# A change to a kernel

A Trainium2 kernel in Tile for eight cores. Each change is traced through the code before it is run; then its result is given, and at the end why.

## The inputs

From the reference program:

~~~python
kernel_name = 'mk_xattn_ffn_d1_seqx_r8_fc46c3'
~~~

The reference program's inputs, by name, type and shape, before any split over the cores:

~~~text
x: bfloat16 [32, 56, 512]
ctx_4096: bfloat16 [32, 1500, 512]
L0_xattn_Wq: bfloat16 [1536, 512]
L0_xattn_Wk: bfloat16 [384, 512]
L0_xattn_Wv: bfloat16 [384, 512]
L0_xattn_Wo: bfloat16 [512, 1536]
L0_ffn_W_gate: bfloat16 [512, 8]
L0_ffn_b_gate: bfloat16 [8]
L0_ffn_W_e: bfloat16 [8, 512, 512]
L0_ffn_b_e: bfloat16 [8, 512]
~~~

## The kernel

This version passes the check below.

~~~python
import concourse.bass as bass
import concourse.masks as masks
from concourse import mybir
F32 = mybir.dt.float32
BF = mybir.dt.bfloat16
I32 = mybir.dt.int32
ACT = mybir.ActivationFunctionType
ALU = mybir.AluOpType
AX = mybir.AxisListType
B = 4
YW = 528
LQ = 56
CTXL = 1500
S = 1556
NT = 13
TS = 128
D = 512
SCALE = 96.0 ** -0.5
CH = [(0, 384), (384, 768), (768, 1152), (1152, 1556)]
CH0 = [(0, 192), (192, 384), (384, 768), (768, 1152), (1152, 1556)]
FC = [(0, 256), (256, 512)]
PARTS = [(0, 12), (12, 24), (24, 36), (36, 47)]
PARTS0 = [(0, 6), (6, 12), (12, 24), (24, 36), (36, 47)]
SAFE_LO = 1e-12
SAFE_HI = 1e18
def input_shard_spec():
    ax = ("core_a", "core_b", "hbm")
    return {"x": (ax, None, None), "ctx_4096": (ax, None, None)}
def kernel(tc, ins, outs):
    nc = tc.nc
    PE = mybir.EngineType.PE
    out = outs[0]
    x_d = ins["x"][:, :, :].flatten_outer_dims()
    ctx_d = ins["ctx_4096"]
    with (
        tc.sbuf_pool(name="const", bufs=1) as cp,
        tc.sbuf_pool(name="work", bufs=2) as wp,
        tc.psum_pool(name="mm", bufs=3) as mmp,
        tc.psum_pool(name="sp", bufs=3) as spp,
        tc.psum_pool(name="op", bufs=1) as opp,
        tc.manual_schedule(),
    ):
        def mm_tile(name):
            return mmp.tile([128, 512], F32, name=name, tag="mm")
        nc.scalar.preload_act_table_set("natural_log_exp_and_others")
        We = cp.tile([128, 8, 4, D], BF, name="We")
        nc.vector.memset(We[:, 0, 0, :], 0.0)
        idf = cp.tile([128, 128], F32, name="idf")
        masks.make_identity(nc, idf[:])
        idb = cp.tile([128, 128], BF, name="idb")
        nc.vector.tensor_copy(idb[:], idf[:])
        ones = cp.tile([97, 128], F32, name="ones")
        nc.vector.memset(ones[:], 1.0)
        onesb = cp.tile([112, 128], BF, name="onesb")
        nc.vector.memset(onesb[:], 0.0)
        nc.vector.memset(onesb[0:1, :], 1.0)
        pw = mm_tile("pw")
        for _ in range(7):
            nc.tensor.matmul(pw[:], We[:, 0, 0, 0:128], We[:, 0, 0, :], start=True, stop=True)
        def load_raw(src_rows, dst, b0, b1):
            for i in range(4):
                nc.sync.dma_start(
                    out=dst[32 * i : 32 * i + 32, b0:b1, :],
                    in_=src_rows[32 * b0 : 32 * b1, 128 * i : 128 * (i + 1)].rearrange("(k s) c -> s k c", s=32),
                )
        raws = {}
        def raw_tile():
            return wp.tile([128, 48, 128], BF, name="raw")
        def new_ctx(b):
            raws[b] = raw_tile()
            nc.gpsimd.memset(raws[b][:, 46, :], 0.0)
        def load_ctx(b, parts):
            r = raws[b]
            src = ctx_d[b]
            for (b0, b1) in parts:
                load_raw(src, r, b0, min(b1, 46))
                if b1 == 47:
                    for i in range(4):
                        nc.sync.dma_start(out=r[32 * i : 32 * i + 28, 46, :], in_=src[1472:1500, 128 * i : 128 * (i + 1)])
            return r
        rawkv = raw_tile()
        wkn = rawkv[:, 0:12, :].rearrange("p (j k) c -> p j (k c)", j=3)
        wvn = rawkv[:, 12:24, :].rearrange("p (j k) c -> p j (k c)", j=3)
        wk_d = ins["L0_xattn_Wk"]
        nc.sync.dma_start(out=wkn[0:96], in_=wk_d[0:288, :].rearrange("(j p) d -> p j d", p=96))
        nc.sync.dma_start(out=wkn[96:128], in_=wk_d[288:384, :].rearrange("(j p) d -> p j d", p=32))
        new_ctx(0)
        load_ctx(0, PARTS0[0:1])
        nc.sync.dma_start(out=wvn, in_=ins["L0_xattn_Wv"][:, :].rearrange("(j p) d -> p j d", p=128))
        load_ctx(0, PARTS0[1:2])
        xs = cp.tile([112, 2, D], BF, name="xs")
        for p in range(2):
            nc.sync.dma_start(out=xs[:, p, :], in_=x_d[112 * p : 112 * (p + 1), :])
        load_ctx(0, PARTS0[2:3])
        load_ctx(0, PARTS0[3:4])
        load_ctx(0, PARTS0[4:5])
        WkT = cp.tile([128, 4, 384], BF, name="WkT")
        WvT = cp.tile([128, 4, 384], BF, name="WvT")
        WqT = cp.tile([128, 2, 3, 4, 4, 32], F32, name="WqT", tag="wq_be")
        def w_perm(src, k0, eng):
            dst = rawkv[:, k0 : k0 + 12, :].rearrange("p (j k) c -> p j (k c)", j=3)
            for j in range(3):
                o = dst[:, j, :].rearrange("p (h e i c) -> p i h e c", h=2, e=2, i=4)
                a = src[:, j, :].rearrange("p (i h c e) -> p i h e c", i=4, h=2, e=2)
                for h in range(2):
                    oh = o[:, :, h]
                    ah = a[:, :, h]
                    if eng[j] == "act":
                        nc.scalar.activation(oh, ah, ACT.Copy)
                    else:
                        getattr(nc, eng[j]).tensor_copy(oh, ah)
            return dst
        def w_transpose(src, dst, j, eng="act", tile=None):
            pw = (tile or mm_tile)("pw")
            pb = pw[:].bitcast(BF)[:, 0:512].rearrange("p (k r) -> p k r", k=4)
            for k in range(4):
                nc.tensor.transpose(pb[:, k, :], src[:, j, 128 * k : 128 * (k + 1)], idb[:])
            if eng == "act":
                nc.scalar.activation(dst[:, :, 128 * j : 128 * (j + 1)], pb, ACT.Copy)
            else:
                nc.vector.tensor_copy(dst[:, :, 128 * j : 128 * (j + 1)], pb)
        CTs = [cp.tile([128, 2, 1568], F32, name=f"CT{k}") for k in range(2)]
        def ct_bf(b):
            return CTs[b % 2][:].bitcast(BF).rearrange("p h (s e) -> p h s e", e=2)
        def transpose_ctx(b, b0, b1):
            rf = raws[b][:].bitcast(F32)
            CT = CTs[b % 2]
            for h in range(2):
                nc.vector.transpose(
                    CT[:, h, 32 * b0 : 32 * b1].rearrange("p (k s) -> p k s", s=32),
                    rf[:, b0:b1, 32 * h : 32 * h + 32],
                )
        def lat_copy(b):
            nc.vector.tensor_copy(CTs[b % 2][:, :, 1500:1556], XT[:, :, LQ * b : LQ * (b + 1)])
        eps = cp.tile([128, 1], F32, name="eps")
        nc.vector.memset(eps[:], 1e-5)
        lnt = {}
        def ln_stats(key, srcs):
            mv = lnt[key] = wp.tile([112, 2, 2], F32, name="mv")
            for k, src in enumerate(srcs):
                st = wp.tile([112, 6], F32, name="st")
                nc.vector.bn_stats(st[:], src)
                nc.vector.bn_aggr(mv[:, k], st[:])
        def ln_rs(key, n):
            mv = lnt[key]
            nc.scalar.activation(mv[:, 0:n, 1], mv[:, 0:n, 1], ACT.Ln, bias=eps[0:112, 0:1])
            nc.scalar.activation(mv[:, 0:n, 1], mv[:, 0:n, 1], ACT.Exp, scale=-0.5)
        def ln_apply(key, k, dst, src):
            mv = lnt[key]
            nc.vector.tensor_scalar(dst, src, mv[:, k, 0:1], mv[:, k, 1:2], op0=ALU.subtract, op1=ALU.mult)
        xp = cp.tile([112, 2, D], BF, name="xp")
        XT = cp.tile([128, 2, 224], F32, name="XT")
        xpf = xp[:].bitcast(F32)
        def x_ln_apply():
            for p in range(2):
                ln_apply(
                    "x", p,
                    xp[:, p, :].rearrange("p (h i w) -> p i h w", h=2, i=4),
                    xs[:, p, :].rearrange("p (i h w) -> p i h w", i=4, h=2),
                )
        def x_transpose():
            for h in range(2):
                pt = sp_tile("pt")
                for p in range(2):
                    nc.tensor.transpose(pt[:, 112 * p : 112 * (p + 1)], xpf[:, p, 128 * h : 128 * (h + 1)], idf[0:112, 0:112])
                nc.vector.tensor_copy(XT[:, h, :], pt[:, 0:224])
        xtb = XT[:].bitcast(BF).rearrange("p h (s e) -> p h s e", e=2)
        KT = cp.tile([96, 4, 13 * TS], BF, name="KT")
        nc.gpsimd.memset(KT[:, :, S : 13 * TS], 0.0)
        XL = cp.tile([128, 2, TS], F32, name="XL")
        nc.gpsimd.memset(XL[:], 0.0)
        P12 = cp.tile([TS, 2, 448], BF, name="P12")
        nc.gpsimd.memset(P12[:], 0.0)
        def p12_clear(b):
            nc.gpsimd.memset(P12[32 * b : 32 * b + 20], 0.0)
        wqb = WqT[:].rearrange("p h j g r c -> p h (j g r c)").bitcast(BF).rearrange("p h (s e) -> p h s e", e=2)
        def k_group(b, cc, j):
            c0, c1 = cc
            n = c1 - c0
            cb = ct_bf(b)
            pk = mm_tile("pk")
            for i in range(4):
                nc.tensor.matmul(
                    pk[:, 0:n], WkT[:, i, 128 * j : 128 * (j + 1)], cb[:, i // 2, c0:c1, i % 2],
                    start=i == 0, stop=i == 3,
                )
            nc.vector.tensor_copy(KT[0:96, j, c0:c1], pk[0:96, 0:n])
            nc.scalar.activation(KT[32 * j : 32 * j + 32, 3, c0:c1], pk[96:128, 0:n], ACT.Copy)
        QT = cp.tile([96, 4, B, 4, LQ], BF, name="QT")
        def q_group(j, g):
            pq = mm_tile("pq")
            col = (j * 4 + g) * 128
            for i in range(4):
                nc.tensor.matmul(
                    pq[:, 0:224], wqb[:, i // 2, col : col + 128, i % 2], xtb[:, i // 2, :, i % 2],
                    start=i == 0, stop=i == 3,
                )
            pv = pq[:, 0:224].rearrange("p (b q) -> p b q", b=B)
            nc.vector.tensor_copy(QT[0:96, j, :, g, :], pv[0:96])
            nc.scalar.activation(QT[32 * j : 32 * j + 32, 3, :, g, :], pv[96:128], ACT.Copy)
        V = [cp.tile([TS, 4, 97], BF, name=f"V{t}") for t in range(NT)]
        for t in range(NT - 1):
            nc.gpsimd.memset(V[t][:, :, 96:97], 1.0)
        nc.gpsimd.memset(V[NT - 1][:, :, 96:97], 0.0)
        for b in range(B):
            nc.gpsimd.memset(V[NT - 1][32 * b : 32 * b + 20, :, 96:97], 1.0)
        def xl_copy():
            nc.gpsimd.tensor_copy(
                XL[:].rearrange("p h (b r) -> p h b r", b=B)[:, :, :, 0:20],
                XT[:].rearrange("p h (b q) -> p h b q", b=B)[:, :, :, 36:56],
            )
        def v_group(b, t, act=False, tile=None):
            if t < NT - 1:
                src = ct_bf(b)[:, :, TS * t : TS * (t + 1)]
            else:
                src = XL[:].bitcast(BF).rearrange("p h (s e) -> p h s e", e=2)
            pv = (tile or mm_tile)("pv")
            for i in range(4):
                nc.tensor.matmul(pv[:, 0:384], src[:, i // 2, :, i % 2], WvT[:, i, :], start=i == 0, stop=i == 3)
            ps = pv[:, 0:384].rearrange("p (k d) -> p k d", k=4)
            if act:
                nc.scalar.activation(V[t][:, :, 0:96], ps, ACT.Copy)
            else:
                nc.vector.tensor_copy(V[t][:, :, 0:96], ps)
        def sp_tile(name):
            return spp.tile([128, 512], F32, name=name, tag="ps")
        def s_half(b, t, pr, negm=None):
            last = t == NT - 1
            s0 = 1536 - 32 * b if last else TS * t
            rows = slice(32 * b, 32 * b + 20) if last else slice(0, TS)
            P = P12[:, pr, :] if last else wp.tile([TS, 448], BF, name="P", bufs=6)[:]
            ps = sp_tile("ps")
            for u in range(2):
                kv = 2 * pr + u
                o = ps[:, 224 * u : 224 * (u + 1)]
                nc.tensor.matmul(
                    o, KT[0:96, kv, s0 : s0 + TS], QT[0:96, kv, b].rearrange("p g q -> p (g q)"),
                    start=True, stop=negm is None, skip_group_check=True,
                )
                if negm is not None:
                    nc.tensor.matmul(o, onesb[0:1, 0:TS], negm[0:1, kv, :], start=False, stop=True, skip_group_check=True)
            nc.scalar.activation(P[rows, :], ps[rows, 0:448], ACT.Exp, scale=SCALE)
            return P
        def av_half(t, pr, P, O, hook=iter(())):
            for u in range(2):
                nc.tensor.matmul(
                    O[pr][0:97, 224 * u : 224 * u + 224], V[t][:, 2 * pr + u, :], P[:, 224 * u : 224 * u + 224],
                    start=(t == 0 and u == 0), stop=t == NT - 1, skip_group_check=True,
                )
                next(hook, None)
        OT = [cp.tile([128, 12, 2, LQ], BF, name=f"OT{p}") for p in range(2)]
        nrm = {}
        def o_norm_start():
            R = wp.tile([97, 2, 448], F32, name="R", bufs=1)
            nrm["ln"] = R
            nrm["R"] = R[0:96]
            nrm["l"] = wp.tile([97, 2, 448], F32, name="l", bufs=1)
        def o_norm_ln(O, a):
            nc.scalar.activation(nrm["ln"][96:97, a], O[a][96:97, 0:448], ACT.Ln)
        def o_norm_exp(a):
            ln = nrm["ln"]
            nc.scalar.activation(ln[96:97, a], ln[96:97, a], ACT.Exp, scale=-1.0)
        lst = cp.tile([97, 2, 2 * B], F32, name="lst")
        def o_norm_l(b, O, a):
            k = 2 * b + a
            nc.scalar.activation(nrm["l"][96:97, a], O[a][96:97, 0:448], ACT.Copy, accum_out=lst[96:97, 0, k : k + 1])
        def o_bc_pool(a):
            nc.gpsimd.partition_broadcast(nrm["R"][:, a, :], nrm["ln"][96:97, a], channels=96)
        def o_bc_pe(O, a):
            nc.vector.tensor_copy(nrm["R"][:, a, :], O[a][0:96, 0:448])
            nrm["P"] = sp_tile("pr")
            nc.tensor.matmul(nrm["P"][0:96, 0:448], ones[96:97, 0:96].bitcast(mybir.dt.float32r), nrm["ln"][96:97, a].bitcast(mybir.dt.float32r), start=True, stop=True)
        def o_norm_mul(b, O, a, pe=False):
            Oa = nrm["R"][:, a, :] if pe else O[a][0:96, 0:448]
            R = nrm["P"][0:96, 0:448] if pe else nrm["R"][:, a, :]
            dst = OT[b // 2][:, 6 * a : 6 * a + 6, b % 2, :].rearrange("p (k j) q -> p k j q", k=2)
            Oa = Oa.rearrange("p (k g q) -> p k g q", k=2, q=LQ)
            R = R.rearrange("p (k g q) -> p k g q", k=2, q=LQ)
            nc.vector.tensor_tensor(dst[0:96], Oa[:, :, 0:3], R[:, :, 0:3], op=ALU.mult)
            for j in range(3):
                js = slice(32 * j, 32 * j + 32)
                nc.vector.tensor_tensor(dst[96:128, :, j], Oa[js, :, 3], R[js, :, 3], op=ALU.mult)
        def o_norm_stats(b, a):
            k = 2 * b + a
            nc.vector.tensor_reduce(lst[96:97, 1, k : k + 1], nrm["l"][96:97, a], axis=AX.X, op=ALU.min)
        WoT = cp.tile([128, 12, D], BF, name="WoT")
        Wgb = cp.tile([128, 4, 8], BF, name="Wgb")
        bg = cp.tile([112, 8], BF, name="bg")
        small = {}
        ros = {}
        def load_wo(n0, n1):
            src = ins["L0_xattn_Wo"][:, :].rearrange("(n s) (h i c) -> i n s h c", s=32, i=3, c=32)
            for n in range(n0, n1):
                ros[n] = wp.tile([128, 4, 4, 32], BF, name="ro", bufs=8)
                for i in range(3):
                    nc.sync.dma_start(out=ros[n][32 * i : 32 * i + 32].rearrange("p k g c -> p (k g) c"), in_=src[i, n])
                nc.sync.dma_start(
                    out=ros[n][96:128, :, 0:3, :].rearrange("p k g c -> p k (g c)"),
                    in_=ins["L0_xattn_Wo"][32 * n : 32 * n + 32, :].rearrange("s (k f) -> s k f", k=4)[:, :, 288:384],
                )
        def wo_transpose(n):
            nc.vector.transpose(
                WoT[:, :, 32 * n : 32 * n + 32].rearrange("p (k j) s -> p k j s", k=4), ros[n][:, :, 0:3, :]
            )
        def load_ffn(e):
            nc.sync.dma_start(out=We[:, e], in_=ins["L0_ffn_W_e"][e].rearrange("(k p) n -> p k n", p=128))
        def load_ffn_small():
            nc.sync.dma_start(out=Wgb[:], in_=ins["L0_ffn_W_gate"][:, :].rearrange("(k p) n -> p k n", p=128))
            nc.sync.dma_start(out=bg[:], in_=ins["L0_ffn_b_gate"][None, :].to_broadcast([112, 8]))
            be = cp.tile([112, 8, D], BF, name="be", tag="wq_be")
            small["be"] = be
            nc.sync.dma_start(out=be[:], in_=ins["L0_ffn_b_e"][None, :, :].to_broadcast([112, 8, D]))
        y = [cp.tile([112, YW], BF, name=f"y{p}") for p in range(2)]
        nc.gpsimd.memset(y[0][:, D:YW], 0.0)
        x2s = [cp.tile([112, D], F32, name=f"x2{p}") for p in range(2)]
        xT2 = [cp.tile([128, 4, 112], BF, name=f"xT{p}") for p in range(2)]
        msk = [cp.tile([112, 8], F32, name=f"msk{p}") for p in range(2)]
        po = {}
        def o_proj(p, h0, h1, tile=None):
            if h0 == 0:
                po[p] = (tile or mm_tile)("po")
            for hd in range(h0, h1) if h0 < 6 else (6, 9, 7, 10, 8, 11):
                nc.tensor.matmul(
                    po[p][0:112, :], OT[p][:, hd].rearrange("p b q -> p (b q)"), WoT[:, hd, :], start=hd == 0, stop=hd == 11,
                    skip_group_check=True,
                )
        def x2_stats(p):
            nc.vector.tensor_tensor(x2s[p][:], po[p][0:112, :], xs[:, p, :], op=ALU.add)
            ln_stats(p, [x2s[p][:]])
        xls, xTl, pgs = {}, {}, {}
        def x2_apply(p):
            xls[p] = wp.tile([112, D], F32, name="xl", tag="u", bufs=3)
            ln_apply(p, 0, xls[p][:], x2s[p][:])
        def x2_transpose(p):
            pt = mm_tile("pt2")
            for k in range(4):
                nc.tensor.transpose(pt[:, 112 * k : 112 * (k + 1)], xls[p][:, 128 * k : 128 * (k + 1)], idf[0:112, 0:112])
            pv = pt[:, 0:448].rearrange("p (k n) -> p k n", k=4)
            nc.scalar.activation(xT2[p][:], pv, ACT.Copy)
            xTl[p] = wp.tile([128, 4, 112], BF, name="xTl", bufs=1)
            nc.vector.tensor_tensor(xTl[p][:], pv, xT2[p][:], op=ALU.subtract)
        def gate_mms(p):
            pgs[p] = sp_tile("pg")
            for n, part in enumerate((xT2[p], xTl[p])):
                for k in range(4):
                    nc.tensor.matmul(
                        pgs[p][0:112, 0:8], part[:, k, :], Wgb[:, k, :], start=n == 0 and k == 0, stop=n == 1 and k == 3,
                        skip_group_check=True,
                    )
                    yield
        def gate_finish(p):
            pg = pgs[p]
            lg = wp.tile([112, 8], F32, name="lg")
            m8 = wp.tile([112, 8], F32, name="m8")
            nc.vector.tensor_tensor(lg[:], pg[0:112, 0:8], bg[:], op=ALU.add)
            nc.vector.max(m8[:], lg[:])
            nc.vector.tensor_scalar(msk[p][:], lg[:], m8[:, 1:2], 0.5, op0=ALU.is_ge, op1=ALU.mult)
        def ffn_mm(p, e, pf, c0, c1, at=0, bias=False, hook=iter(())):
            o = pf[0:112, at : at + c1 - c0]
            if bias:
                nc.tensor.matmul(o, onesb[:, 0:112], small["be"][:, e, c0:c1], start=True, stop=False, skip_group_check=True)
            for k in range(4):
                nc.tensor.matmul(
                    o, xT2[p][:, k, :], We[:, e, k, c0:c1], start=k == 0 and not bias, stop=k == 3, skip_group_check=True
                )
                next(hook, None)
        def pair_mm(p, q, c0, c1, hook=iter(()), bias=False, tile=None):
            pf = (tile or (sp_tile if q == 1 else mm_tile))("pf")
            for k in range(2):
                ffn_mm(p, 2 * q + k, pf, c0, c1, (c1 - c0) * k, bias=bias, hook=hook)
            return pf
        def pair_add(q, c0, c1, pf):
            w = c1 - c0
            u = wp.tile([112, D], F32, name="u", bufs=3)
            nc.vector.tensor_tensor(
                u[:, 0 : 2 * w].rearrange("p (e d) -> p e d", e=2), pf[0:112, 0 : 2 * w].rearrange("p (e d) -> p e d", e=2),
                small["be"][:, 2 * q : 2 * q + 2, c0:c1], op=ALU.add,
            )
            return u
        def ffn_pair(p, q, c0, c1):
            return pair_add(q, c0, c1, pair_mm(p, q, c0, c1))
        def relu_pair(p, q, w, u):
            r = wp.tile([112, D], F32, name="r", bufs=6)
            rs = [r[:, w * k : w * k + w] for k in range(2)]
            for k in range(2):
                nc.scalar.activation(rs[k], u[0:112, w * k : w * k + w], ACT.Relu, scale=msk[p][:, 2 * q + k : 2 * q + k + 1])
            return rs
        def ffn0_pair(c, q, eng=nc.vector):
            c0, c1 = FC[c]
            xc = x2s[0][:, c0:c1]
            u = ffn_pair(0, q, c0, c1)
            rs = []
            def act(dve=False):
                if dve:
                    w = c1 - c0
                    r = wp.tile([112, D], F32, name="r", bufs=6)
                    rs.extend([r[:, 0:w], r[:, w : 2 * w]])
                    nc.vector.scalar_tensor_tensor(
                        r[:].rearrange("p (e d) -> p e d", e=2), u[:].rearrange("p (e d) -> p e d", e=2), 0.0,
                        msk[0][:, 2 * q : 2 * q + 2, None].to_broadcast([112, 2, w]), op0=ALU.max, op1=ALU.mult,
                    )
                else:
                    rs.extend(relu_pair(0, q, c1 - c0, u))
            def acc():
                if q < 3:
                    for k in range(2):
                        nc.gpsimd.tensor_tensor(xc, xc, rs[k], op=ALU.add)
                else:
                    eng.tensor_tensor(rs[0], rs[0], rs[1], op=ALU.add)
            def fin():
                eng.tensor_tensor(y[0][:, c0:c1], rs[0], xc, op=ALU.add)
            return act, acc, fin
        def ffn_chunks(p, hook, fin_gate, sum0, finish0):
            (a0, a1), (b0, b1) = FC
            w = a1 - a0
            h = w // 2
            xa, xb = x2s[p][:, a0:a1], x2s[p][:, b0:b1]
            def add(o, i, j, eng=nc.vector):
                eng.tensor_tensor(o, i, j, op=ALU.add)
            f0 = pair_mm(p, 0, a0, a1, hook)
            for _ in hook:
                pass
            fin_gate()
            u0 = pair_add(0, a0, a1, f0)
            ra = [relu_pair(p, 0, w, u0)]
            u1 = ffn_pair(p, 1, a0, a1)
            sum0()
            for k in range(2):
                add(xa, xa, ra[0][k], nc.gpsimd)
            u2 = ffn_pair(p, 2, a0, a1)
            finish0()
            ra.append(relu_pair(p, 1, w, u1))
            for k in range(2):
                add(xa, xa, ra[1][k], nc.gpsimd)
            ra.append(relu_pair(p, 2, w, u2))
            u3 = ffn_pair(p, 3, a0, a1)
            ra.append(relu_pair(p, 3, w, u3))
            add(ra[2][0], ra[2][0], ra[2][1])
            v0 = ffn_pair(p, 0, b0, b1)
            rb0 = relu_pair(p, 0, w, v0)
            v1 = ffn_pair(p, 1, b0, b1)
            for k in range(2):
                add(xb, xb, rb0[k], nc.gpsimd)
            rb1 = relu_pair(p, 1, w, v1)
            add(ra[3][0], ra[3][0], ra[3][1])
            add(ra[2][0], ra[2][0], ra[3][0])
            add(y[p][:, a0:a1], ra[2][0], xa)
            exchange1(0)
            add(rb1[0], rb1[0], rb1[1])
            p2 = pair_mm(p, 2, b0, b1, bias=True)
            rb2 = relu_pair(p, 2, w, p2)
            add(rb1[0], rb1[0], xb)
            add(rb2[0], rb2[0], rb2[1], nc.gpsimd)
            pc = [pair_mm(p, 3, b0 + h * i, b0 + h * i + h, bias=True, tile=t) for i, t in enumerate((sp_tile, mm_tile))]
            rc = relu_pair(p, 3, h, pc[0])
            rt = wp.tile([112, D], F32, name="r", bufs=6)
            rd = [rt[:, 0:h], rt[:, h : 2 * h]]
            nc.scalar.activation(rd[0], pc[1][0:112, 0:h], ACT.Relu, scale=msk[p][:, 6:7])
            add(rc[0], rc[0], rc[1])
            nc.vector.tensor_scalar(rd[1], pc[1][0:112, h : 2 * h], msk[p][:, 7:8], 0.0, op0=ALU.mult, op1=ALU.max)
            add(rd[0], rd[0], rd[1])
            add(rb1[0], rb1[0], rb2[0])
            for i, r in enumerate((rc[0], rd[0])):
                add(y[p][:, b0 + h * i : b0 + h * i + h], rb1[0][:, h * i : h * i + h], r)
            exchange1(1)
        def o_tile():
            return [opp.tile([128, 512], F32, name=f"O{a}") for a in range(2)]
        def wq_transpose(j, h):
            hs = slice(32 * h, 32 * h + 32)
            nc.vector.transpose(WqT[:, h, j, :, 0:3, :], rq[:, 12 * j : 12 * j + 12, hs].rearrange("p (g r) c -> p g r c", g=4))
            nc.vector.transpose(WqT[:, h, j, :, 3, :], rq[:, 36:48, hs].rearrange("p (g r) c -> p r g c", g=4)[:, j])
        of = out[:, :, :].flatten_outer_dims().rearrange("(r a p) d -> p a r d", r=8, a=2)
        recv = {}
        ex = {}
        fl = cp.tile([97, 8], F32, name="fl")
        fi = cp.tile([97, 1], I32, name="fi")
        def recv_region(w, flat, o):
            return flat[:, o : o + 8 * w].rearrange("p (r f) -> p r f", r=8)
        def exchange(body):
            f0 = raw_tile()[0:112].rearrange("p k c -> p (k c)")
            f1 = raw_tile()[0:112].rearrange("p k c -> p (k c)")
            recv["pa"] = recv_region(256, f0, 0)
            recv["pb"] = recv_region(YW - 256, f0, 2048)
            for i, (c0, c1) in enumerate(FC):
                recv[i] = recv_region(c1 - c0, f1, 8 * c0)
            keys = ["pa", "pb"] + list(range(len(FC)))
            with tc.collective(
                replica_groups=[list(range(8))], shared_outs=[recv[k] for k in keys], sems=len(keys)
            ) as cc:
                ex["cc"] = cc
                ex["sem"] = dict(zip(keys, cc.sems))
                body()
        def send(key, src):
            cc, sem = ex["cc"], ex["sem"][key]
            cc.remote_dma_broadcast_einops(recv[key], src, remote_sem=sem, repeat="R p f -> S p R f")
            cc.wait_inc(sem, 16, acquire=[recv[key]])
        def exchange0(c):
            c0, c1 = FC[c]
            key = "pb" if c else "pa"
            send(key, y[0][:, c0 : YW if c else c1])
            nc.sync.dma_start(out=of[:, 0, :, c0:c1], in_=recv[key][:, :, 0 : c1 - c0])
        def exchange1(i):
            c0, c1 = FC[i]
            send(i, y[1][:, c0:c1])
            if i == 0:
                return
            nc.scalar.activation(fl[0:1, 0:1], y[1][0:1, D - 1 : D], ACT.Copy)
            for k, eng in enumerate((nc.scalar, nc.sync)):
                k0, k1 = FC[k]
                eng.dma_start(out=of[:, 1, :, k0:k1], in_=recv[k])
        def make_flag():
            f = fl[96:97]
            nc.vector.tensor_reduce(f[:, 0:1], lst[96:97, 0, :], axis=AX.X, op=ALU.add)
            nc.vector.tensor_reduce(f[:, 1:2], lst[96:97, 1, :], axis=AX.X, op=ALU.min)
            nc.gpsimd.tensor_scalar(f[:, 2:3], f[:, 0:1], SAFE_HI, None, op0=ALU.is_le)
            nc.gpsimd.tensor_scalar(f[:, 3:4], f[:, 1:2], SAFE_LO, f[:, 2:3], op0=ALU.is_ge, op1=ALU.mult)
            nc.gpsimd.tensor_scalar(y[0][96:97, D : D + 1], f[:, 3:4], -1.0, 1.0, op0=ALU.mult, op1=ALU.add)
        def kgen(b):
            return [(b, c, j) for c in CH for j in range(3)]
        def norm_step(k, b, O):
            if k < 2:
                o_norm_ln(O, k)
            elif k < 4:
                o_norm_exp(k - 2)
                o_bc_pool(k - 2)
            elif k < 6:
                o_norm_l(b, O, k - 4)
        wkp = w_perm(wkn, 24, ("vector", "act", "gpsimd"))
        w_transpose(wkp, WkT, 0)
        transpose_ctx(0, *PARTS0[0])
        w_transpose(wkp, WkT, 1, "dve")
        w_transpose(wkp, WkT, 2)
        wvp = w_perm(wvn, 36, ("vector", "gpsimd", "act"))
        for j in range(3):
            k_group(0, CH0[0], j)
        for j, eng in ((0, "act"), (1, "dve"), (2, "dve")):
            w_transpose(wvp, WvT, j, eng, sp_tile)
        transpose_ctx(0, *PARTS0[1])
        v_group(0, 0, act=True)
        for j in range(3):
            k_group(0, CH0[1], j)
        rawq = raw_tile()
        load_raw(ins["L0_xattn_Wq"], rawq, 0, 24)
        load_raw(ins["L0_xattn_Wq"], rawq, 24, 48)
        rq = rawq[:].bitcast(F32)
        transpose_ctx(0, *PARTS0[2])
        for t in range(1, 3):
            v_group(0, t, act=True)
        for j in range(3):
            k_group(0, CH0[2], j)
        transpose_ctx(0, *PARTS0[3])
        ln_stats("x", [xs[:, p, :] for p in range(2)])
        for t in range(3, 6):
            v_group(0, t, act=True, tile=sp_tile)
        ln_rs("x", 2)
        for j in range(3):
            k_group(0, CH0[3], j)
            if j == 0:
                x_ln_apply()
        x_transpose()
        transpose_ctx(0, *PARTS0[4])
        lat_copy(0)
        xl_copy()
        for t in range(6, 9):
            v_group(0, t, act=True, tile=sp_tile)
        for j in range(3):
            k_group(0, CH0[4], j)
            if j < 2:
                wq_transpose(0, j)
        for h in range(4):
            wq_transpose(1 + h // 2, h % 2)
        new_ctx(1)
        load_ctx(1, PARTS)
        for t in range(9, 12):
            v_group(0, t, act=True, tile=sp_tile)
        for j in range(3):
            for g in range(4):
                q_group(j, g)
        v_group(0, 12, act=True, tile=sp_tile)
        load_wo(0, 8)
        new_ctx(2)
        load_ctx(2, PARTS)
        O = None
        for b in range(B):
            if b:
                Op = O
                for k, (kb, c, j) in enumerate(kgen(b)):
                    if k:
                        k_group(kb, c, j)
                    if k == 0:
                        for pr in range(2):
                            av_half(NT - 1, pr, Pp[pr], Op)
                        p12_clear(b - 1)
                        o_norm_start()
                    norm_step(k, b - 1, Op)
                for a in range(2):
                    o_norm_mul(b - 1, Op, a)
                for t in range(4):
                    v_group(b, t, act=True)
                if b == 2:
                    o_proj(0, 0, 12)
                    x2_stats(0)
                if b == 3:
                    for q in range(2):
                        act, acc, _ = ffn0_pair(0, q)
                        act()
                        acc()
            if b == B - 1:
                break
            O = o_tile()
            Pp = None
            for t in range(NT):
                P = [s_half(b, t, pr) for pr in range(2)]
                if b > 0 and t + 4 < NT - 1:
                    v_group(b, t + 4)
                if b == 2:
                    if t == 0:
                        ln_rs(0, 1)
                    if t == 1:
                        x2_apply(0)
                    if t == 3:
                        x2_transpose(0)
                    if t == 5:
                        gmm = gate_mms(0)
                    if t == 7:
                        gate_finish(0)
                if b and t in (2, 3):
                    o_norm_stats(b - 1, t - 2)
                if t % 3 == 1 and t // 3 < 4:
                    transpose_ctx(b + 1, *PARTS[t // 3])
                    if t // 3 == 3:
                        lat_copy(b + 1)
                n = t - 8 if b == 0 else t + 5
                if (b == 0 and t >= 8) or (b == 1 and n < 16):
                    wo_transpose(n)
                    if n < 8:
                        load_wo(n + 8, n + 9)
                if t:
                    for pr in range(2):
                        av_half(t - 1, pr, Pp[pr], O, gmm if b == 2 and t >= 5 else iter(()))
                Pp = P
            if b == 1:
                load_ffn_small()
                new_ctx(3)
                load_ctx(3, PARTS)
                for e in range(8):
                    load_ffn(e)
            k_group(*kgen(b + 1)[0])
        def last_batch():
            b = B - 1
            O = o_tile()
            lead = 7
            seq = [(0, t) for t in range(lead)]
            for k in range(NT - lead):
                seq += [(1, k), (0, lead + k)]
            seq += [(1, t) for t in range(NT - lead, NT)]
            vat = {max(seq.index((0, t)) - (1 if t > 5 else 8 - t), 0): t for t in range(4, NT - 1)}
            Ps = []
            for k, (pr, t) in enumerate(seq):
                Ps.append(s_half(b, t, pr))
                if k in vat:
                    v_group(b, vat[k])
                if k > 1:
                    av_half(seq[k - 2][1], seq[k - 2][0], Ps[k - 2], O)
                if k in (2, 3):
                    o_norm_stats(b - 1, k - 2)
                if k == 20:
                    o_norm_start()
                    o_norm_ln(O, 0)
                if k == 21:
                    o_norm_exp(0)
                    fm = ffn0_pair(0, 2)
                    fm[0](True)
                    fm[1]()
                if k == 23:
                    o_bc_pe(O, 0)
                if k == 24:
                    o_norm_mul(b, O, 0, pe=True)
            av_half(NT - 2, 1, Ps[-2], O)
            av_half(NT - 1, 1, Ps[-1], O)
            o_norm_ln(O, 1)
            o_norm_exp(1)
            o_norm_l(b, O, 0)
            o_proj(1, 0, 6, sp_tile)
            o_bc_pe(O, 1)
            o_norm_mul(b, O, 1, pe=True)
            o_norm_l(b, O, 1)
            fa = ffn0_pair(0, 3, nc.gpsimd)
            fa[0]()
            o_norm_stats(b, 0)
            fa[1]()
            fa[2]()
            exchange0(0)
            o_proj(1, 6, 12)
            x2_stats(1)
            ln_rs(1, 1)
            f0 = ffn0_pair(1, 0)
            f0[0]()
            f0[1]()
            x2_apply(1)
            f1 = ffn0_pair(1, 1)
            f2 = ffn0_pair(1, 2)
            x2_transpose(1)
            f1[0]()
            f1[1]()
            f2[0]()
            f2[1]()
            f3 = ffn0_pair(1, 3)
            f3[0]()
            o_norm_stats(b, 1)
            make_flag()
            def finish0():
                f3[2]()
                exchange0(1)
            ffn_chunks(1, gate_mms(1), lambda: gate_finish(1), f3[1], finish0)
        exchange(last_batch)
        def safe_path():
            for b in range(B):
                new_ctx(b)
                load_ctx(b, PARTS)
                for pt in PARTS:
                    transpose_ctx(b, *pt)
                lat_copy(b)
                for c in CH:
                    for j in range(3):
                        k_group(b, c, j)
                for t in range(NT - 1):
                    v_group(b, t)
                p12_clear((b + 3) % 4)
                nm = wp.tile([1, 4, 224], BF, name="nm", bufs=1)
                for kv in range(4):
                    for hf in range(2):
                        mx = wp.tile([112, 6], F32, name="mx", bufs=1)
                        mb = wp.tile([112, 1], BF, name="mb", bufs=1)
                        q2 = QT[0:96, kv, b, 2 * hf : 2 * hf + 2].rearrange("p g q -> p (g q)")
                        for c, (c0, c1) in enumerate(CH):
                            pm = mm_tile("pm")
                            nc.tensor.matmul(pm[0:112, 0 : c1 - c0], q2, KT[0:96, kv, c0:c1], start=True, stop=True)
                            nc.vector.tensor_reduce(mx[:, c : c + 1], pm[0:112, 0 : c1 - c0], axis=AX.X, op=ALU.max)
                        nc.vector.tensor_reduce(mx[:, 4:5], mx[:, 0:4], axis=AX.X, op=ALU.max)
                        nc.vector.tensor_scalar(mb[:], mx[:, 4:5], -1.0, None, op0=ALU.mult)
                        pr = mm_tile("pr")
                        nc.tensor.matmul(pr[0:1, 0:112], mb[:], idb[0:112, 0:112], start=True, stop=True)
                        nc.vector.tensor_copy(nm[0:1, kv, 112 * hf : 112 * (hf + 1)], pr[0:1, 0:112])
                O = o_tile()
                for t in range(NT):
                    for pr in range(2):
                        av_half(t, pr, s_half(b, t, pr, negm=nm), O)
                o_norm_start()
                for a in range(2):
                    o_norm_ln(O, a)
                    o_norm_exp(a)
                    o_bc_pe(O, a)
                    o_norm_mul(b, O, a, pe=True)
            for p in range(2):
                o_proj(p, 0, 12)
                x2_stats(p)
                ln_rs(p, 1)
                x2_apply(p)
                x2_transpose(p)
                for _ in gate_mms(p):
                    pass
                gate_finish(p)
            for c in range(2):
                for q in range(4):
                    act, acc, fin = ffn0_pair(c, q)
                    act()
                    acc()
                fin()
            def resend():
                exchange0(0)
                ffn_chunks(1, iter(()), lambda: None, lambda: None, lambda: exchange0(1))
            exchange(resend)
        nc.vector.tensor_reduce(fl[96:97, 4:5], recv["pb"][96:97, :, 256:257].rearrange("p r o -> p o r"), axis=AX.X, op=ALU.max)
        nc.vector.tensor_copy(fi[96:97], fl[96:97, 4:5])
        unsafe = nc.values_load(fi[96:97, 0:1], min_val=0, max_val=1, skip_runtime_bounds_check_because="the value is a 0/1 comparison result")
        with tc.If(unsafe == 1):
            safe_path()
~~~

## The check

Each version is built for the chip and then run in the instruction-level simulator with its race detector on. The run must end, and the outputs must be finite and agree with the reference within bounds. A version can fail by a data race, a semaphore race, a deadlock, NaN or inf, wrong values, a read of memory that it has not written, or a refusal by the build. The simulator fills memory that was never written with NaN and refuses most reads of bytes that still belong to an earlier tile. Tile gives a tile its slot at its first write; tiles of one tag take their slots in the order in which the code first writes them, while other ready work may be reordered; a deadlock over slots is found when the kernel is built.

## Change 1, to the kernel above

~~~diff
--- before.py
+++ after.py
@@ -97,24 +97,12 @@
         WkT = cp.tile([128, 4, 384], BF, name="WkT")
         WvT = cp.tile([128, 4, 384], BF, name="WvT")
         WqT = cp.tile([128, 2, 3, 4, 4, 32], F32, name="WqT", tag="wq_be")
-        def w_perm(src, k0, eng):
-            dst = rawkv[:, k0 : k0 + 12, :].rearrange("p (j k) c -> p j (k c)", j=3)
-            for j in range(3):
-                o = dst[:, j, :].rearrange("p (h e i c) -> p i h e c", h=2, e=2, i=4)
-                a = src[:, j, :].rearrange("p (i h c e) -> p i h e c", i=4, h=2, e=2)
-                for h in range(2):
-                    oh = o[:, :, h]
-                    ah = a[:, :, h]
-                    if eng[j] == "act":
-                        nc.scalar.activation(oh, ah, ACT.Copy)
-                    else:
-                        getattr(nc, eng[j]).tensor_copy(oh, ah)
-            return dst
         def w_transpose(src, dst, j, eng="act", tile=None):
             pw = (tile or mm_tile)("pw")
+            sv = src[:, j, :].rearrange("p (i h c e) -> p h e i c", i=4, h=2, e=2)
             pb = pw[:].bitcast(BF)[:, 0:512].rearrange("p (k r) -> p k r", k=4)
             for k in range(4):
-                nc.tensor.transpose(pb[:, k, :], src[:, j, 128 * k : 128 * (k + 1)], idb[:])
+                nc.tensor.transpose(pb[:, k, :], sv[:, k // 2, k % 2], idb[:])
             if eng == "act":
                 nc.scalar.activation(dst[:, :, 128 * j : 128 * (j + 1)], pb, ACT.Copy)
             else:
@@ -453,13 +441,10 @@
             add(rb2[0], rb2[0], rb2[1], nc.gpsimd)
             pc = [pair_mm(p, 3, b0 + h * i, b0 + h * i + h, bias=True, tile=t) for i, t in enumerate((sp_tile, mm_tile))]
             rc = relu_pair(p, 3, h, pc[0])
-            rt = wp.tile([112, D], F32, name="r", bufs=6)
-            rd = [rt[:, 0:h], rt[:, h : 2 * h]]
-            nc.scalar.activation(rd[0], pc[1][0:112, 0:h], ACT.Relu, scale=msk[p][:, 6:7])
-            add(rc[0], rc[0], rc[1])
-            nc.vector.tensor_scalar(rd[1], pc[1][0:112, h : 2 * h], msk[p][:, 7:8], 0.0, op0=ALU.mult, op1=ALU.max)
+            rd = relu_pair(p, 3, h, pc[1])
+            add(rc[0], rc[0], rc[1], nc.gpsimd)
+            add(rb1[0], rb1[0], rb2[0])
             add(rd[0], rd[0], rd[1])
-            add(rb1[0], rb1[0], rb2[0])
             for i, r in enumerate((rc[0], rd[0])):
                 add(y[p][:, b0 + h * i : b0 + h * i + h], rb1[0][:, h * i : h * i + h], r)
             exchange1(1)
@@ -525,23 +510,23 @@
                 o_bc_pool(k - 2)
             elif k < 6:
                 o_norm_l(b, O, k - 4)
-        wkp = w_perm(wkn, 24, ("vector", "act", "gpsimd"))
-        w_transpose(wkp, WkT, 0)
+        w_transpose(wkn, WkT, 0)
         transpose_ctx(0, *PARTS0[0])
-        w_transpose(wkp, WkT, 1, "dve")
-        w_transpose(wkp, WkT, 2)
-        wvp = w_perm(wvn, 36, ("vector", "gpsimd", "act"))
-        for j in range(3):
-            k_group(0, CH0[0], j)
-        for j, eng in ((0, "act"), (1, "dve"), (2, "dve")):
-            w_transpose(wvp, WvT, j, eng, sp_tile)
+        w_transpose(wkn, WkT, 1, "dve")
+        w_transpose(wkn, WkT, 2)
+        k_group(0, CH0[0], 0)
+        k_group(0, CH0[0], 1)
+        w_transpose(wvn, WvT, 0, "act", sp_tile)
+        w_transpose(wvn, WvT, 1, "dve", sp_tile)
+        k_group(0, CH0[0], 2)
+        w_transpose(wvn, WvT, 2, "dve", sp_tile)
         transpose_ctx(0, *PARTS0[1])
         v_group(0, 0, act=True)
         for j in range(3):
             k_group(0, CH0[1], j)
         rawq = raw_tile()
-        load_raw(ins["L0_xattn_Wq"], rawq, 0, 24)
-        load_raw(ins["L0_xattn_Wq"], rawq, 24, 48)
+        for k0 in (36, 0, 12, 24):
+            load_raw(ins["L0_xattn_Wq"], rawq, k0, k0 + 12)
         rq = rawq[:].bitcast(F32)
         transpose_ctx(0, *PARTS0[2])
         for t in range(1, 3):
@@ -563,12 +548,14 @@
         xl_copy()
         for t in range(6, 9):
             v_group(0, t, act=True, tile=sp_tile)
+        for h in range(2):
+            wq_transpose(0, h)
         for j in range(3):
             k_group(0, CH0[4], j)
             if j < 2:
-                wq_transpose(0, j)
-        for h in range(4):
-            wq_transpose(1 + h // 2, h % 2)
+                wq_transpose(1, j)
+        for h in range(2):
+            wq_transpose(2, h)
         new_ctx(1)
         load_ctx(1, PARTS)
         for t in range(9, 12):
~~~

### Trace

1. Hunks in order.
 - Hunk 1 deletes `w_perm` and changes `w_transpose`. The transpose source becomes `sv[:, k // 2, k % 2]`, a strided view of raw weights, and PSUM tile `pw` keeps its tag.
 - Hunk 2, in `ffn_chunks`: `rt` and its two halves become `relu_pair(p, 3, h, pc[1])`, the `rc` add moves to GpSimd, and the `rb1` add moves up. It touches tag `r` (bufs=6) and the PSUM tile `pc[1]`.
 - Hunk 3 drops `wkp`/`wvp`, interleaves three `k_group` calls with the `WvT` transposes, and loads `rawq` in four pieces of 12 blocks, 36 first.
 - Hunk 4 moves `wq_transpose(0, *)` ahead of `k_group(0, CH0[4], *)`, with j=1 inside the loop and j=2 after it.

2. Is the permutation preserved? The old destination was `(h e i c)` with h=2, e=2, i=4, c=32, so its column is 256h + 128e + 32i + c. Block k of 128 columns therefore had h = k//2 and e = k%2, with 32i + c inside.
 The new `sv` splits the source column as 128i + 64h + 2c + e.
 - k=0: h=0, e=0, offset 0, pattern [128,4],[2,32].
 - k=1: offset 1, same steps.
 - k=2: offset 64.
 - k=3: offset 65; its last element is 65 + 384 + 62 = 511, inside the row of 512.
 Output row 32i + c of block k holds the same source column as before, so `WkT` and `WvT` keep their contents.

3. Are the transpose operands legal? `in_` is now [128, 4, 32] instead of [128, 128], and it cannot be flattened: 32·2 = 64 is not the step 128.
 The output `pb[:, k, :]` is [128, 128] bf16 at 256·k bytes, unit step, even length, 4-byte aligned. By the Trainium skill's PSUM page, a 2-byte transpose writes pairs as words, and with this output every element lands at its own address.
 The input is read from SBUF: dim 0 carries the partitions and the later dims step within the row, as the SBUF page requires. Offset 65 is 130 bytes, a multiple of 2, so it is aligned for bf16.
 The count is 4·32 = 128, matching the output's 128 partitions, and K=128 matches `idb`.
 Whether the builder's transpose insists on a two-dimensional `in_` is not decided by any printed line, and the Trainium skill does not say. This stays a residual risk, without evidence of a refusal.

4. Are all the bytes read by the transposes written? `wkn` is blocks 0 to 11 of `rawkv`, filled by two DMAs: partitions 0–95 and 96–127, all j. `wvn` is blocks 12 to 23, filled by one DMA over 128 partitions.
 Blocks 24 to 47, formerly the destination of `w_perm`, are now neither written nor read through `rawkv`.
 The names `wkp` and `wvp` had no other users; the new calls pass `wkn` and `wvn`, both defined above. The read is on TensorE where formerly three engines read these bytes, and Tile derives the DMA waits from the accesses. The step closes on those three DMA lines.

5. Slots of tag `raw`, two of them: `rawkv` first, `raws[0]` second.
 `rawq` is third and takes the slot of `rawkv`. Its last reader is now `w_transpose(wvn, WvT, 2, "dve", sp_tile)`, written before `rawq = raw_tile()`.
 `raws[1]` takes the slot of `raws[0]`, last read by `transpose_ctx(0, *PARTS0[4])`, written earlier.
 `raws[2]` takes the slot of `rawq`, last read by `wq_transpose(2, 1)`, before `new_ctx(2)`. No first write waits for a later-written reader.

6. PSUM in the new interleaving. Tag `mm` (3): three `WkT` tiles, then `pk` for j=0, 1, 2. Tag `ps` (3): three `WvT` tiles in between.
 `pk` j=0 needs the release of the `pw` for `WkT` j=0, whose reader is the ScalarE copy issued earlier; j=1 needs the VectorE copy; j=2 the next ScalarE copy. All precede.
 `WvT` j=0, the first `ps` tile, waits for nothing. `WkT` is complete before the first `k_group`, and `CT` columns 0–191 come from `PARTS0[0]` = (0, 6).
 `v_group(0, 0)` reads all of `WvT`, whose third transpose stands before it, and `CT` columns 0–127. No tile is held across a wait on its own successor.

7. The `rawq` loads: k0 = 36, 0, 12, 24 cover blocks 36–47, 0–11, 12–23, 24–35. That is all 48 once, rows up to 32·48 = 1536 = 4·4·96.
 `wq_transpose(0, h)` reads blocks 0–11 and 36–47, the first two pieces; j=1 reads 12–23; j=2 reads 24–35. Even if the third or fourth piece is late, the tile accesses give each reader its own wait.
 All six pairs (0,0), (0,1), (1,0), (1,1), (2,0), (2,1) occur before `q_group`. The transposes wait on loads that wait on PE reads of `rawkv`, and those reads and what they need are written earlier, so the VectorE queue forms no cycle.

8. `relu_pair(p, 3, h, pc[1])`: w = h = 128, so k=0 reads columns 0–127 with `msk[:, 6:7]`, k=1 columns 128–255 with `msk[:, 7:8]`.
 Formerly the second half was max(x·m, 0). Now it is relu(m·x), the same value. ScalarE reads PSUM and writes fp32 SBUF, which is legal.
 `pair_mm` with width 128 fills columns 0–255 of `pc[1]`, bias included, so nothing unwritten is read.

9. Tag `r` in `ffn_chunks`: ra0, ra1, ra2, ra3, rb0, rb1, rb2, rc, rd, nine tiles as before.
 rc (8th) takes ra1's slot, whose last readers are the GpSimd adds before ra2. rd (9th) finds a free slot too: even ra2 is last read by the add into `y[p][:, a0:a1]`, earlier on VectorE. No new deadlock over slots.

10. `add(rc[0], rc[0], rc[1], nc.gpsimd)` touches SBUF only, so GpSimd's lack of PSUM does not bite. It follows the GpSimd add on rb2.
 The same partitions are used by both, so each Q7 core keeps to its own 16; Tile also adds the RAW waits.
 VectorE then adds `rb2[0]` into `rb1[0]`, adds the `rd` halves, and reads `rc[0]` for y columns 256–383 and `rd[0]` for 384–511. Both `y` writes precede `exchange1(1)`. The earlier `add(rb1[0], rb1[0], xb)` is unchanged, so the sum is complete. The order of the two VectorE adds does not matter: they touch different tiles.

11. Neighbours: VectorE inputs `rb1[0]`, `rb2[0]`, `rd[0]`, `rd[1]` all start at partition 0, so the cross-quadrant hang is absent. Rounding differs only by which engine adds in fp32. Semaphores, remote sends and the collective are untouched.

12. Weighing. Values, slots, PSUM ordering and writers all close. The riskiest new access is the transpose from `sv[:, k // 2, k % 2]`, closed for values by the `p (i h c e) -> p h e i c` split. What remains open is only a shape check in the builder on the three-dimensional input. The forecast is that the version passes, a build refusal being the main alternative.

Verdict before the run: it passes the check (chance of passing: 81 in 100).

### Result

The version was refused by the build.

~~~text
AssertionError: matmul: the stationary operand (lhsT) lowers to [[6144, 128], [128, 4], [2, 32]], which must be a [K, M] pattern with exactly one free dimension (got 3 dims including the partition dim); slice or rearrange lhsT so its free dims merge (the compiler back end: "RHS AP can only have one free dimension")
~~~

## Trying a fix

The message refuses a matmul whose stationary operand is [[6144, 128], [128, 4], [2, 32]]. The 6144 is one row of `rawkv`, 48·128 elements, and [128, 4], [2, 32] are the dims i and c of `sv[:, k // 2, k % 2]`. So the operand is the data input of `nc.tensor.transpose` in `w_transpose`. The c run spans 32·2 = 64 elements while i steps 128, so the two cannot merge into one free dimension. The deleted `w_perm` had made each block contiguous. Step 3 saw the shape but left its legality open. A repair needs inputs with one free dimension and the same output rows 32i + c. Splitting each transpose by i supplies both without the staging copies. All six calls use this helper, so one place mends `WkT` and `WvT`.

~~~diff
--- before.py
+++ after.py
@@ -103,5 +103,6 @@
             pb = pw[:].bitcast(BF)[:, 0:512].rearrange("p (k r) -> p k r", k=4)
             for k in range(4):
-                nc.tensor.transpose(pb[:, k, :], sv[:, k // 2, k % 2], idb[:])
+                for i in range(4):
+                    nc.tensor.transpose(pb[32 * i : 32 * i + 32, k, :], sv[:, k // 2, k % 2, i], idb[:])
             if eng == "act":
                 nc.scalar.activation(dst[:, :, 128 * j : 128 * (j + 1)], pb, ACT.Copy)
~~~

Each input is now [128, 32] with the single step 2, and four outputs at partitions 0, 32, 64 and 96 fill every row of block k before the one evacuation. Tiles and slots are unchanged; each call issues 16 transposes instead of 4. The new risk is the builder's handling of a column tile at a nonzero output start, 96 above all, which no printed matmul uses. A pass is likely, since those starts are legal column tiles. Chance of passing: 80 in 100.

The patched version was refused by the build.

~~~text
[INTERNAL_ERROR] [NCC_INLA001] Unhandled exception with message: === BIR verification failed ===
Reason: Instruction output is consumed by FP32r matmult I-2210 but is not rounded to FP32r
Instruction: I-2170
Opcode: Activation
Instruction Source: (Activation: I-2170)Source Kernel "test_kernel:timed_kernel"File "kernel.py",line 248
~~~

### A second try, on top of the first

The first fault is gone: no message about a stationary operand remains, and another refusal shows. Activation I-2170, line 248, feeds FP32r matmult I-2210 without rounding to FP32r. By line count, 248 is the Ln activation in `o_norm_ln`, writing `nrm["ln"][96:97, a]` as F32. `o_norm_exp` overwrites the row in place, also as F32. The only float32r matmul is in `o_bc_pe`, which bitcasts that row and `ones`; a bitcast rounds nothing. No changed line touches this chain. Likely the shifted instruction stream only exposed it to the verifier; no message shows how. A repair needs rounded producers or an F32 consumer. Rounding Ln would lose precision before Exp and on the `partition_broadcast` path too. Reading both operands as the F32 they are mends every call.

~~~diff
--- before.py
+++ after.py
@@ -259,5 +259,5 @@
             nc.vector.tensor_copy(nrm["R"][:, a, :], O[a][0:96, 0:448])
             nrm["P"] = sp_tile("pr")
-            nc.tensor.matmul(nrm["P"][0:96, 0:448], ones[96:97, 0:96].bitcast(mybir.dt.float32r), nrm["ln"][96:97, a].bitcast(mybir.dt.float32r), start=True, stop=True)
+            nc.tensor.matmul(nrm["P"][0:96, 0:448], ones[96:97, 0:96], nrm["ln"][96:97, a], start=True, stop=True)
         def o_norm_mul(b, O, a, pe=False):
             Oa = nrm["R"][:, a, :] if pe else O[a][0:96, 0:448]
~~~

No float32r operand remains, so no producer has to be rounded for one. The product is 1.0 times an F32 reciprocal, at least as precise as before, with the same output of 448 columns in one bank and the same tiles and slots. The open risk is a later verifier complaint or a simulator finding about the column-tiled transposes, which the refusal may still hide. A pass is somewhat more likely than not. Chance of passing: 77 in 100.

The patched version passed the check.

The run confirms that the patched version passes; it was not run on a chip. Splitting the transposes cures the first fault and keeps the change, at 16 transposes per call instead of 4. The F32 matmul was not tested alone and gives up float32r. "A repair needs rounded producers or an F32 consumer" is too strong: the kernel before the change passed with neither. That the instruction stream "only exposed it" was a guess.

## Why change 1 failed

The build's message gives the deciding rule: the stationary operand of a matmul must be a `[K, M]` pattern with exactly one free dimension, and a transpose's data is that operand. Before the change `w_perm` copied the weights into permuted order, so `src[:, j, 128 * k : 128 * (k + 1)]` was one contiguous run.

The second message gives another rule, as it puts it for this Activation: its output, consumed by an FP32r matmult, must be rounded to FP32r. The F32 operands in `o_bc_pe` take that matmul away. The same activation and float32r lines passed before the change, so the runs do not show why the verifier refused them here. With the split transposes alone the build refused the version, and with this edit added it passed; whether another edit would have served was not tried.

On a chip. The build refuses this version, so no program exists and nothing reaches a chip.

The trace in hindsight. Step 3 went wrong. It found that the view "cannot be flattened", then tested the operand only against SBUF's rule on partitions and later dims, alignment and counts. It left the shape rule as "a residual risk, without evidence of a refusal" and never asked for the operand's role in the matmul. The Trainium skill's page on TensorE says that a transpose is a matmul with `out = in.T @ identity`, and that a matmul computes `lhsT.T @ rhs`; so the strided data is `lhsT`. That role, and the deleted `w_perm` copies that had given this operand one run, were in view. Step 12 then narrowed the open point to the right place and still forecast a pass.

Step 7 is inexact: for each j the second line of `wq_transpose` reads four of the blocks 36–47, namely 36+j, 39+j, 42+j and 45+j, while the step gives all twelve to j=0 and none to j=1 and j=2. Each reader still has its own wait, so its conclusion stands.

The trace did not look at the float32r bitcast in `o_bc_pe`. No changed line touches it, and the kernel before the change passed with it, so the printed lines gave no ground to forecast the second refusal.

To carry over. When a change feeds a strided view straight to a TensorE transpose, treat the data as the stationary operand and check that its free dims merge into one step and count; two dims that do not merge are refused by the build.
